# A change to a kernel

A Trainium2 kernel in Tile. Each change is traced through the code before it is run; then its result is given, and at the end why.

## The inputs

From the reference program:

~~~python
kernel_name = 'mk_macaron_d1_jaxref_r8_b32a26'
_drawn_inputs = setup_inputs
def setup_inputs(seed: int=0):
    np.random.seed(seed)
    _w = jnp.asarray
    def _L0_attn_setup():
        import jax, jax.numpy as jnp
        import numpy as np
        D_MODEL = 256
        N_HEADS = 16
        HEAD_DIM = D_MODEL // N_HEADS
        ROPE_THETA = 10000.0
        BATCH = 2
        SEQ_LEN = 256
        def _apply_rope(x):
            S = x.shape[2]
            inv_freq = 1.0 / ROPE_THETA ** (jnp.arange(0, HEAD_DIM, 2, dtype=jnp.float32) / HEAD_DIM)
            t = jnp.arange(S, dtype=jnp.float32)
            freqs = jnp.outer(t, inv_freq)
            cos = jnp.cos(freqs)
            sin = jnp.sin(freqs)
            x1 = x[..., 0::2]
            x2 = x[..., 1::2]
            rot = jnp.stack([x1 * cos - x2 * sin, x1 * sin + x2 * cos], axis=-1)
            return rot.reshape(x.shape)
        key = jax.random.key(seed)
        ks = jax.random.split(key, 5)
        scale = 1.0 / np.sqrt(D_MODEL)
        x = jax.random.normal(ks[0], (BATCH, SEQ_LEN, D_MODEL), dtype=jnp.float32)
        Wq = jax.random.normal(ks[1], (D_MODEL, D_MODEL), dtype=jnp.float32) * scale
        Wk = jax.random.normal(ks[2], (D_MODEL, D_MODEL), dtype=jnp.float32) * scale
        Wv = jax.random.normal(ks[3], (D_MODEL, D_MODEL), dtype=jnp.float32) * scale
        Wo = jax.random.normal(ks[4], (D_MODEL, D_MODEL), dtype=jnp.float32) * scale
        return {'x': x, 'Wq': Wq, 'Wk': Wk, 'Wv': Wv, 'Wo': Wo}
    _L0_attn_in = _L0_attn_setup()
    def _L0_ffn_setup():
        import jax, jax.numpy as jnp
        import numpy as np
        EPS = 1e-08
        def _bit_quant(w):
            scale = jnp.maximum(jnp.mean(jnp.abs(w)), EPS)
            w_ternary = jnp.clip(jnp.round(w / scale), -1.0, 1.0)
            return w + jax.lax.stop_gradient(w_ternary - w)
        key = jax.random.key(seed)
        k = jax.random.split(key, 5)
        emb, dff = (256, 1024)
        B, S = (4, 256)
        x = jax.random.normal(k[0], (B, S, emb), dtype=jnp.float32)
        w1 = jax.random.normal(k[1], (dff, emb), dtype=jnp.float32) * 0.02
        b1 = jax.random.normal(k[2], (dff,), dtype=jnp.float32) * 0.02
        w2 = jax.random.normal(k[3], (emb, dff), dtype=jnp.float32) * 0.02
        b2 = jax.random.normal(k[4], (emb,), dtype=jnp.float32) * 0.02
        return {'x': x, 'w1': w1, 'b1': b1, 'w2': w2, 'b2': b2}
    _L0_ffn_in = _L0_ffn_setup()
    _d = {'L0_attn_x': _L0_attn_in['x'], 'L0_attn_Wq': _L0_attn_in['Wq'], 'L0_attn_Wk': _L0_attn_in['Wk'], 'L0_attn_Wv': _L0_attn_in['Wv'], 'L0_attn_Wo': _L0_attn_in['Wo'], 'L0_ffn_w1': _L0_ffn_in['w1'], 'L0_ffn_b1': _L0_ffn_in['b1'], 'L0_ffn_w2': _L0_ffn_in['w2'], 'L0_ffn_b2': _L0_ffn_in['b2']}
    _x0 = _d['L0_attn_x']
    _d['L0_attn_x'] = jax.random.normal(jax.random.fold_in(jax.random.key(seed), 1), (16, 256, 256), dtype=_x0.dtype)
    del _x0
    return _d
def setup_inputs(seed=0):
    import zlib
    import numpy as np
    out = dict(_drawn_inputs(seed))
    spreads = {}
    factors = {'L0_attn_Wq': 8.0,
     'L0_attn_Wk': 8.0,
     'L0_attn_Wv': 8.0,
     'L0_attn_Wo': 8.0,
     'L0_ffn_b1': 8.0,
     'L0_ffn_b2': 200.0}
    for name, (base, spread) in spreads.items():
        noise = np.random.default_rng([zlib.crc32(name.encode()), seed]).standard_normal(out[name].shape)
        drawn = base * np.exp(spread * noise) if base else spread * noise
        out[name] = jnp.asarray(drawn.astype(out[name].dtype))
    for name, factor in factors.items():
        out[name] = (out[name] * factor).astype(out[name].dtype)
    return out
~~~

## The kernel

This version passes the check below.

~~~python
from contextlib import ExitStack
import concourse.bass as bass
import concourse.tile as tile
from concourse import mybir
from concourse.masks import make_causal_mask, make_identity
from concourse._compat import with_exitstack
FP = mybir.dt.float32
FR = mybir.dt.float32r
AF = mybir.ActivationFunctionType
ALU = mybir.AluOpType
AX = mybir.AxisListType
PSUM = bass.MemoryType.PSUM
P = 128
D = 256
KC = D // P
FF = 1024
NFC = FF // P
H = 16
HD = D // H
S = 256
LN_EPS = 1e-5
QUANT_EPS = 1e-8
MASKED = -1e30
@with_exitstack
def kernel_body(
    ctx: ExitStack,
    tc: tile.TileContext,
    x: bass.AP,
    wqkvT: bass.AP,
    woT: bass.AP,
    w1T: bass.AP,
    b1T: bass.AP,
    w2T: bass.AP,
    b2: bass.AP,
    rope_c: bass.AP,
    rope_s: bass.AP,
    out: bass.AP,
):
    nc = tc.nc
    NT = x.shape[0]
    NB = NT // S
    NTILE = NT // P
    BT = 4
    TB = BT * P
    NBLK = NT // TB
    const = ctx.enter_context(tc.tile_pool(name="const", bufs=1))
    state = ctx.enter_context(tc.tile_pool(name="state", bufs=1))
    small = ctx.enter_context(tc.tile_pool(name="small", bufs=4))
    fp = ctx.enter_context(tc.tile_pool(name="ffn", bufs=2))
    pp = ctx.enter_context(tc.tile_pool(name="proj", bufs=2))
    hp = ctx.enter_context(tc.tile_pool(name="heads", bufs=2))
    prp = ctx.enter_context(tc.tile_pool(name="probs", bufs=5))
    ps_w = ctx.enter_context(tc.tile_pool(name="ps_w", bufs=2, space=PSUM))
    ps_m = ctx.enter_context(tc.tile_pool(name="ps_m", bufs=2, space=PSUM))
    ps_mm = ctx.enter_context(tc.tile_pool(name="ps_mm", bufs=2, space=PSUM))
    w1q = const.tile([P, KC, FF], FR, name="w1q")
    w2q = const.tile([P, NFC, D], FR, name="w2q")
    wqk = const.tile([P, KC, 2, 2, 4, 2, HD], FP, name="wqk")
    wv = const.tile([P, KC, D], FP, name="wv")
    wo = const.tile([P, KC, D], FP, name="wo")
    b1_sb = const.tile([P, NFC], FP, name="b1_sb")
    b2_sb = const.tile([P, D], FP, name="b2_sb")
    cos_sb = const.tile([P, 2, HD], FP, name="cos_sb")
    sin_sb = const.tile([P, 2, HD], FP, name="sin_sb")
    xs = [state.tile([P, BT, D], FP, name=f"x_{i}") for i in range(NBLK)]
    flat1, flat2 = (state.tile([P, 2 * FF], FP, name=f"w_{n}") for n in range(2))
    w1 = flat1.rearrange("p (k f) -> p k f", k=KC)
    w2 = flat2.rearrange("p (k d) -> p k d", k=NFC)
    def load_x(i, t0=0, t1=BT, queue=nc.sync):
        rows = slice(i * TB + t0 * P, i * TB + t1 * P)
        queue.dma_start(
            out=xs[i][:, t0:t1, :], in_=x[rows, :].rearrange("(n p) d -> p n d", p=P)
        )
    for t, queue in ((0, nc.sync), (2, nc.scalar)):
        load_x(0, t, t + 2, queue)
    for k, queue in enumerate((nc.sync, nc.scalar)):
        queue.dma_start(out=w1[:, k, :], in_=w1T[k * P : (k + 1) * P, :])
    nc.sync.dma_start(out=b1_sb, in_=b1T)
    nc.sync.dma_start(out=w2, in_=w2T.rearrange("(k p) d -> p k d", p=P))
    nc.sync.dma_start(out=b2_sb, in_=b2.to_broadcast([P, D]))
    for i in range(1, NBLK):
        load_x(i)
    for k in range(KC):
        rows = slice(k * P, (k + 1) * P)
        nc.sync.dma_start(out=wv[:, k, :], in_=wqkvT[rows, 2 * D :])
        for at in range(0, 2 * D, 4 * HD):
            n, j, e = at // D, at // P % 2, at // (4 * HD) % 2
            nc.sync.dma_start(
                out=wqk[:, k, n, j, :, e, :],
                in_=wqkvT[rows, at : at + 4 * HD].rearrange("p (r d) -> p r d", d=HD),
            )
    nc.sync.dma_start(out=wo, in_=woT.rearrange("(k p) f -> p k f", p=P))
    nc.sync.dma_start(out=cos_sb, in_=rope_c.rearrange("(c p) d -> p c d", p=P))
    nc.sync.dma_start(out=sin_sb, in_=rope_s.rearrange("(c p) d -> p c d", p=P))
    ident = const.tile([P, P], FP, name="ident")
    make_identity(nc, ident)
    averaging = const.tile([P, P], FP, name="averaging")
    nc.gpsimd.memset(averaging, 1.0 / (D * FF))
    mask_q = const.tile([P, S], FP, name="mask_q")
    nc.gpsimd.memset(mask_q[:, 0:P], 0.0)
    make_causal_mask(nc, mask_q[:, P:S], mask_val=MASKED)
    mask_k = const.tile([P, P], FP, name="mask_k")
    nc.gpsimd.memset(mask_k, 0.0)
    nc.gpsimd.affine_select(
        out=mask_k,
        in_=mask_k,
        compare_op=ALU.is_ge,
        fill=MASKED,
        base=0,
        pattern=[[1, P]],
        channel_multiplier=-1,
    )
    power = const.tile([P, BT], FP, name="power")
    nc.gpsimd.memset(power, -0.5)
    warm = const.tile([P, 1], FP, name="warm")
    nc.scalar.activation(warm, power[:, 0:1], AF.Gelu)
    vals = [state.tile([P, 2, H, 32], FP, name=f"vals_{i}") for i in range(2)]
    for v in vals:
        nc.gpsimd.memset(v, 0.0)
        nc.gpsimd.memset(v[:, :, :, HD : HD + 1], 1.0)
    maxes = [state.tile([P, 2, 2, P], FP, name=f"maxes_{i}") for i in range(2)]
    for v in maxes:
        nc.gpsimd.memset(v, 0.0)
    mv = [state.tile([P, NTILE, 2], FP, name=f"mv_{i}") for i in range(3)]
    rstd = [state.tile([P, NTILE], FP, name=f"rstd_{i}") for i in range(3)]
    class InOrder:
        def __init__(self, engine):
            self.engine = engine
        def __getattr__(self, name):
            def traced(*args, **kwargs):
                return tc.keep_in_program_order(getattr(self.engine, name)(*args, **kwargs))
            return traced
    tensor, vector, scalar, gpsimd, sync = (
        InOrder(engine) for engine in (nc.tensor, nc.vector, nc.scalar, nc.gpsimd, nc.sync)
    )
    def tokens(n):
        return xs[n // BT][:, n % BT, :]
    def stats(ln, n):
        st = small.tile([P, 6], FP, name="st")
        vector.bn_stats(st, tokens(n))
        vector.bn_aggr(mv[ln][:, n, :], st)
    def finish_stats(ln, first, n):
        var = small.tile([P, BT], FP, name="var")
        gpsimd.tensor_scalar(
            var[:, 0:n], mv[ln][:, first : first + n, 1], LN_EPS, 1.0, ALU.add, ALU.mult
        )
        gpsimd.tensor_tensor(
            rstd[ln][:, first : first + n], var[:, 0:n], power[:, 0:n], ALU.pow
        )
    def normalize(ln, n, to, engine=None):
        (engine or vector).tensor_scalar(
            to,
            tokens(n),
            mv[ln][:, n, 0:1],
            rstd[ln][:, n : n + 1],
            ALU.subtract,
            ALU.mult,
        )
    half = [small.tile([P, 2], FP, name=f"half_{n}", bufs=1) for n in range(2)]
    totals = [small.tile([P, 2], FP, name=f"totals_{n}", bufs=1) for n in range(2)]
    def sizes(n):
        for k in range(2):
            part = (flat1, flat2)[n][:, k * FF : (k + 1) * FF]
            total = totals[n][:, k : k + 1]
            if n == 0 and k == 0:
                vector.tensor_reduce(total, part, AX.X, ALU.add, apply_absolute_value=True)
            else:
                size = w2q[:, k * NFC // 2 : (k + 1) * NFC // 2, :]
                scalar.activation(
                    size.rearrange("p k d -> p (k d)"), part, AF.Abs, accum_out=total
                )
    def threshold(n):
        mean = ps_mm.tile([P, 1], FP, name="mm")
        for k in range(2):
            total = totals[n][:, k : k + 1]
            tensor.matmul(mean, averaging, total, start=(k == 0), stop=(k == 1))
        for k, factor in enumerate((0.5, -0.5)):
            vector.tensor_scalar(
                half[n][:, k : k + 1], mean, QUANT_EPS, factor, ALU.max, ALU.mult
            )
    def signs(n, of):
        w, to = of((w1, w2)[n]), of((w1q, w2q)[n])
        vector.tensor_scalar(to, w, half[n][:, 1:2], None, ALU.is_lt)
        vector.scalar_tensor_tensor(
            to, w, half[n][:, 0:1], to.bitcast(FP), ALU.is_gt, ALU.subtract
        )
    cosT = const.tile([P, S], FP, name="cosT")
    sinT = const.tile([P, S], FP, name="sinT")
    own = [const.tile([P, 1], FP, name=f"own_{e}") for e in range(2)]
    one = [const.tile([P, 1], FP, name=f"one_{e}") for e in range(2)]
    def make_tables():
        tp = ps_mm.tile([P, 2, S], FP, name="mm")
        for n, table in enumerate((cos_sb, sin_sb)):
            wide = small.tile([P, 2, P // HD, HD], FP, name="wide", bufs=2)
            gpsimd.tensor_copy(wide, table.unsqueeze(2).to_broadcast([P, 2, P // HD, HD]))
            for c in range(2):
                tensor.transpose(
                    tp[:, n, c * P : (c + 1) * P],
                    wide[:, c, :, :].rearrange("p h d -> p (h d)"),
                    ident,
                )
        scalar.copy(cosT, tp[:, 0, :])
        scalar.copy(sinT, tp[:, 1, :])
        columns = ident.rearrange("p (r e d) -> p r e d", e=2, d=HD)
        for e in range(2):
            vector.tensor_reduce(own[e], columns[:, :, e, :], AX.XY, ALU.add)
            vector.tensor_reduce(one[e], columns[:, :, 1 - e, 0:1], AX.XY, ALU.add)
    LATE = 2
    def ffn(ln, after):
        xn, xnT, hT, ys = {}, {}, {}, {}
        def measure(i):
            if ln == 0:
                for t in range(BT):
                    stats(0, i * BT + t)
                finish_stats(0, i * BT, BT)
        def prepare(i, engine=None):
            xn[i] = fp.tile([P, BT, D], FP, name="xn", bufs=1)
            for t in range(BT):
                normalize(ln, i * BT + t, xn[i][:, t, :], engine)
            xnT[i] = [fp.tile([P, KC, TB], FR, name=f"xnT_{n}") for n in range(2)]
        def add_bias(i):
            gpsimd.tensor_add(xs[i], xs[i], b2_sb.unsqueeze(1).to_broadcast([P, BT, D]))
        def turn_in(i, k):
            tp = ps_mm.tile([P, TB], FP, name="mm")
            for t in range(BT):
                tensor.transpose(
                    tp[:, t * P : (t + 1) * P], xn[i][:, t, k * P : (k + 1) * P], ident
                )
            high, rest = (xnT[i][n][:, k, :] for n in range(2))
            scalar.copy(high, tp)
            return lambda: vector.tensor_sub(rest, tp, high.bitcast(FP))
        first = {}
        def up_first(i, f):
            h = first[i, f] = ps_m.tile([P, TB], FP, name="m")
            for n in range(2):
                for k in range(KC):
                    tensor.matmul(
                        h,
                        w1q[:, k, f * P : (f + 1) * P],
                        xnT[i][n][:, k, :],
                        start=(n == 0 and k == 0),
                        stop=(n == 1 and k == KC - 1),
                    )
        def up(i, f):
            if (i, f) not in first:
                up_first(i, f)
            h = first.pop((i, f))
            high = fp.tile([P, TB], FR, name="h_high", bufs=LATE + 3)
            rest = fp.tile([P, TB], FR, name="h_rest", bufs=LATE + 3)
            whole = fp.tile([P, TB], FP, name="h_whole", bufs=3)
            scalar.activation(high, h, AF.Gelu, bias=b1_sb[:, f : f + 1])
            scalar.activation(whole, h, AF.Gelu, bias=b1_sb[:, f : f + 1])
            engine = gpsimd if f in (1, 3, 5) and not (ln == 0 and i == NBLK - 1) else vector
            engine.tensor_sub(rest, whole, high.bitcast(FP))
            hT[i, f] = (high, rest)
        def down(i, f):
            if f == 0 and ln == 2 and i == NBLK - 1:
                ys[i] = [ps_mm.tile([P, 2, D], FP, name="mm") for t in range(0, BT, 2)]
            elif f == 0:
                y = ps_w.tile([P, BT, D], FP, name="w")
                ys[i] = [y[:, t : t + 2, :] for t in range(0, BT, 2)]
            parts = hT.pop((i, f))
            order = [(t, n) for t in range(BT) for n in range(2)]
            if ln == 2 and (i, f) == (NBLK - 1, NFC - 1):
                order = [(t, n) for n in range(2) for t in range(BT)]
            for t, n in order:
                tensor.matmul(
                    ys[i][t // 2][:, t % 2, :],
                    parts[n][:, t * P : (t + 1) * P],
                    w2q[:, f, :],
                    start=(f == 0 and n == 0 and t % 2 == 0),
                    stop=(f == NFC - 1 and n == 1 and t % 2 == 1),
                )
            if f == NFC - 1:
                for t in range(0, BT, 2):
                    xt = xs[i][:, t : t + 2, :]
                    vector.scalar_tensor_tensor(
                        xt, ys[i][t // 2], 0.5, xt, ALU.mult, ALU.add
                    )
                for t in range(0, BT, 2):
                    after(i, t)
        def begin():
            measure(0)
            if ln == 0:
                sizes(0)
            prepare(0)
            if ln == 0:
                threshold(0)
                signs(0, lambda w: w[:, :, 0 : FF // 2])
            for k in range(KC):
                turn_in(0, k)()
            if ln == 0:
                signs(0, lambda w: w[:, :, FF // 2 :])
                sizes(1)
        def step(u):
            i, f = divmod(u, NFC)
            if i < NBLK:
                up(i, f)
                if ln == 0 and u == 0:
                    threshold(1)
                if ln == 0 and u in (0, 3):
                    part = slice(0, NFC // 2) if u == 0 else slice(NFC // 2, NFC)
                    signs(1, lambda w: w[:, part, :])
                if ln == 0 and u == 4:
                    gpsimd.tensor_scalar(b2_sb, b2_sb, 0.5, 0.0, ALU.mult, ALU.add)
                if u == 1:
                    measure(1)
                if ln == 0 and f >= 4 and i + 2 < NBLK:
                    stats(0, (i + 2) * BT + f - 4)
                    if f == NFC - 1:
                        finish_stats(0, (i + 2) * BT, BT)
                if i + 1 < NBLK and (ln, i) != (2, 0):
                    if f == 3:
                        prepare(i + 1)
                    if f in (5, 6):
                        turn_in(i + 1, f - 5)()
                if f == (1 if i == NBLK - 1 else 6):
                    add_bias(i)
            if u >= LATE:
                down(*divmod(u - LATE, NFC))
            if ln == 0 and u == 2 * NFC + 2:
                make_tables()
            if ln == 0 and u < (NBLK - 1) * NFC and later:
                later.pop(0)()
        return begin, step, prepare, turn_in, up_first
    FFN_STEPS = NBLK * NFC + LATE
    later = []
    def after_first(i, t):
        todo = [lambda n=n: stats(1, i * BT + t + n) for n in range(2)]
        if t == BT - 2:
            todo.append(lambda: finish_stats(1, i * BT, BT))
        later.extend(todo)
    xn_a, xnT, qT, kT, o, oT, y_a = {}, {}, {}, {}, {}, {}, {}
    pT, sums = {}, {}
    raw, pair = (
        [flat1[:, at : at + 2 * S].rearrange("p (n s) -> p n s", n=2) for at in range(k, k + 4 * S, 2 * S)]
        for k in (0, 4 * S)
    )
    qk = [flat2[:, at : at + 2 * S].rearrange("p (n s) -> p n s", n=2) for at in (0, 2 * S)]
    def ready_x(b, engine=gpsimd):
        xn_a[b] = pp.tile([P, 2, D], FP, name="xn_a", bufs=1)
        for c in range(2):
            normalize(1, 2 * b + c, xn_a[b][:, c, :], engine)
    def turn_x(b):
        tp = ps_mm.tile([P, KC, S], FP, name="mm")
        for k in range(KC):
            for c in range(2):
                tensor.transpose(
                    tp[:, k, c * P : (c + 1) * P], xn_a[b][:, c, k * P : (k + 1) * P], ident
                )
        xnT[b] = pp.tile([P, KC, S], FP, name="xnT_a", bufs=3)
        scalar.copy(xnT[b], tp)
    def project_qk(b, j):
        to = ps_mm.tile([P, 2, S], FP, name="mm")
        for n in range(2):
            for k in range(KC):
                tensor.matmul(
                    to[:, n, :],
                    wqk[:, k, n, j].rearrange("p r e d -> p (r e d)"),
                    xnT[b][:, k, :],
                    start=(k == 0),
                    stop=(k == KC - 1),
                )
        scalar.copy(raw[j], to)
        for n in range(2):
            sync.dma_start(out=pair[j][n::2], in_=raw[j][1 - n :: 2])
    def rotate(b, j, *parts):
        if 0 in parts:
            gpsimd.tensor_mul(qk[j], raw[j], cosT.unsqueeze(1).to_broadcast([P, 2, S]))
        if 1 in parts:
            gpsimd.tensor_mul(pair[j], pair[j], sinT.unsqueeze(1).to_broadcast([P, 2, S]))
        if 2 in parts:
            gpsimd.tensor_add(qk[j], qk[j], pair[j])
    def spread(b, j, e):
        if (j, e) == (0, 0):
            qT[b] = hp.tile([P, 4, S], FP, name="qT", bufs=3)
            kT[b] = hp.tile([P, 4, S], FP, name="kT", bufs=3)
        g = 2 * j + e
        scalar.activation(qT[b][:, g, :], qk[j][:, 0, :], AF.Identity, scale=own[e])
        scalar.activation(
            kT[b][:, g, :], qk[j][:, 1, :], AF.Identity, bias=one[e], scale=own[e]
        )
    def project_v(b, c):
        v = ps_mm.tile([P, D], FP, name="mm")
        for k in range(KC):
            tensor.matmul(
                v,
                xnT[b][:, k, c * P : (c + 1) * P],
                wv[:, k, :],
                start=(k == 0),
                stop=(k == KC - 1),
            )
        scalar.copy(vals[b % 2][:, c, :, 0:HD], v.rearrange("p (h d) -> p h d", d=HD))
    def turn_max(b, j):
        tp = ps_mm.tile([P, S], FP, name="mm")
        for c in range(2):
            tensor.transpose(tp[:, c * P : (c + 1) * P], maxes[b % 2][:, c, j, :], ident)
        mT = hp.tile([P, S], FP, name="mT")
        scalar.copy(mT, tp)
        for e in range(2):
            rows = slice(HD * (1 - e), P, 32)
            sync.dma_start(out=qT[b][rows, 2 * j + e, :], in_=mT[rows, :])
    def scores(bw, pw, bm, pm):
        w = m = None
        if bw is not None:
            w = ps_w.tile([P, 2, 512], FP, name="w")
        if bm is not None and bw is None:
            both = ps_w.tile([P, 2, 512], FP, name="w")
            m = [both[:, j, :] for j in range(2)]
        elif bm is not None:
            m = [ps_m.tile([P, 512], FP, name="m") for j in range(2)]
        for c in range(2):
            for j in range(2):
                if w is not None:
                    h = 2 * pw + j
                    rows, g = slice(32 * (h % 4), 32 * (h % 4) + 32), h // 4
                    tensor.matmul(
                        w[:, j, c * S : S + c * P],
                        kT[bw][rows, g, c * P : (c + 1) * P],
                        qT[bw][rows, g, c * P : S],
                        start=(c == 0),
                        stop=(c == 1),
                    )
                if m is not None:
                    h = 2 * pm + j
                    rows, g = slice(32 * (h % 4), 32 * (h % 4) + 32), h // 4
                    tensor.matmul(
                        m[j][:, c * P : c * P + (c + 1) * P],
                        qT[bm][rows, g, c * P : (c + 1) * P],
                        kT[bm][rows, g, 0 : (c + 1) * P],
                        start=(c == 0),
                        stop=(c == 1),
                    )
        if m is not None:
            for j in range(2):
                h = 2 * pm + j
                at = 32 * (h % 4) + HD * (1 - h // 4 % 2)
                for c in range(2):
                    cols = (c + 1) * P
                    vector.tensor_tensor_reduce(
                        out=pp.tile([P, S], FP, name="masked")[:, 0:cols],
                        in0=m[j][:, c * P : c * P + cols],
                        in1=mask_q[:, S - cols : S],
                        scale=-1.0,
                        scalar=-MASKED,
                        op0=ALU.add,
                        op1=ALU.min,
                        accum_out=maxes[bm % 2][:, c, h // 8, at : at + 1],
                    )
        def weigh():
            at = w.rearrange("p h (d w) -> p h d w", w=2 * P)[:, :, :, 0:P]
            mask = mask_k.unsqueeze(1).unsqueeze(1).to_broadcast([P, 2, 2, P])
            vector.tensor_add(at, at, mask)
            pT[bw, pw] = prp.tile([P, 2, S + P], FP, name="pT")
            scalar.activation(pT[bw, pw], w[:, :, 0 : S + P], AF.Exp, scale=HD**-0.5)
        return weigh if w is not None else lambda: None
    def attend(b, half):
        av = ps_mm.tile([P, 2, S], FP, name="mm")
        for n in range(2):
            g = 2 * half + n
            for c in range(2):
                for r in range(4):
                    tensor.matmul(
                        av[32 * r : 32 * r + 32, n, c * P : S],
                        vals[b % 2][:, c, 4 * g + r, :],
                        pT[b, 2 * g + r // 2][:, r % 2, c * S : S + c * P],
                        start=(c == 0),
                        stop=(c == 1),
                    )
        sums[b, half] = pp.tile([P, 2, S], FP, name="avs")
        scalar.copy(sums[b, half], av)
    def divide(b, half):
        if half == 0:
            o[b] = pp.tile([P, 2, H, HD], FP, name="o")
        tp = ps_mm.tile([P, 2, 8, 32], FP, name="mm")
        for c in range(2):
            for n in range(2):
                tensor.transpose(
                    tp[:, c, 4 * n : 4 * n + 4, :].rearrange("p h d -> p (h d)"),
                    sums[b, half][:, n, c * P : (c + 1) * P],
                    ident,
                )
        inv = pp.tile([P, 2, 8, 1], FP, name="inv")
        vector.reciprocal(inv, tp[:, :, :, HD : HD + 1])
        vector.tensor_mul(
            o[b][:, :, 8 * half : 8 * half + 8, :],
            tp[:, :, :, 0:HD],
            inv.to_broadcast([P, 2, 8, HD]),
        )
    def turn_out(b):
        tp = ps_mm.tile([P, KC, S], FP, name="mm")
        for k in range(KC):
            for c in range(2):
                tensor.transpose(
                    tp[:, k, c * P : (c + 1) * P],
                    o[b][:, c, 8 * k : 8 * k + 8, :].rearrange("p h d -> p (h d)"),
                    ident,
                )
        oT[b] = pp.tile([P, KC, S], FP, name="oT")
        scalar.copy(oT[b], tp)
    def project_out(b):
        y = y_a[b] = ps_mm.tile([P, 2, D], FP, name="mm")
        for c in range(2):
            for k in range(KC):
                tensor.matmul(
                    y[:, c, :],
                    oT[b][:, k, c * P : (c + 1) * P],
                    wo[:, k, :],
                    start=(k == 0),
                    stop=(k == KC - 1),
                )
    def add_out(b):
        at = 2 * b % BT
        xt = xs[2 * b // BT][:, at : at + 2, :]
        vector.tensor_add(xt, y_a[b], xt)
    def last_stats(b):
        for c in range(2):
            stats(2, 2 * b + c)
        finish_stats(2, 2 * b, 2)
    VALUES = {0: (8, 10), 1: (5, 7), NB - 1: (1, 3)}
    def slot(b, p, more=lambda: None):
        bw, bm = (n if 0 <= n < NB else None for n in (b - 1, b))
        up, now, past, last = (n if 0 <= n < NB else None for n in (b + 1, b, b - 1, b - 2))
        if p == 0 and 0 <= b - 3 < NB:
            add_out(b - 3)
        weigh = scores(bw, p, bm, p ^ 1)
        if p == 0 and last is not None:
            attend(last, 1)
        if p == 1 and past is not None:
            turn_max(past, 1)
        if p == 5:
            if now is not None:
                turn_max(now, 0)
            if last is not None:
                turn_out(last)
        for n, at in ((past, p + 8), (now, p)):
            slots = VALUES.get(n, (2, 6))
            if n is not None and at in slots:
                project_v(n, slots.index(at))
        if p in (1, 3) and up is not None:
            project_qk(up, p // 2)
        if p in (2, 3, 4, 5) and up is not None:
            rotate(up, p // 2 - 1, *((1, 2) if p % 2 else (0,)))
        if p == 4 and past is not None:
            attend(past, 0)
        if p == 6 and b + 2 < NB:
            turn_x(b + 2)
        if p == 7:
            if last is not None and b < NB - 1:
                project_out(last)
            if b + 3 < NB:
                ready_x(b + 3)
            if up is not None:
                spread(up, 0, 0)
        more()
        weigh()
        if p == 2 and last is not None:
            divide(last, 1)
        if p == 5 and past is not None:
            divide(past, 0)
        if p == 0 and 0 <= b - 3 < NB:
            last_stats(b - 3)
        for n, at in ((up, {7: (0, 1)}), (now, {2: (1, 0), 3: (1, 1)})):
            if n is not None and p in at:
                spread(n, *at[p])
        if b >= 1 and p % 2 == 1 and later:
            later.pop(0)()
    head = {
        38: lambda: ready_x(0, vector),
        40: lambda: turn_x(0),
        41: lambda: ready_x(1, vector),
        42: lambda: project_qk(0, 0),
        44: lambda: rotate(0, 0, 0),
        45: lambda: turn_x(1),
        46: lambda: project_qk(0, 1),
        47: lambda: rotate(0, 0, 1),
        48: lambda: rotate(0, 0, 2),
        50: lambda: (rotate(0, 1, 0), spread(0, 0, 0)),
        52: lambda: (rotate(0, 1, 1), spread(0, 0, 1)),
        55: lambda: rotate(0, 1, 2),
        56: lambda: ready_x(2, vector),
    }
    HEAD = 59
    begin, step, *_ = ffn(0, after_first)
    begin()
    for u in range(FFN_STEPS):
        step(u)
        head.get(u, lambda: None)()
        if u >= HEAD:
            slot(0, u - HEAD)
    for p in range(FFN_STEPS - HEAD, 8):
        slot(0, p)
    for b in range(1, NB - 1):
        for p in range(8):
            slot(b, p)
    def store(i, t):
        parts = [(t, 2, nc.sync)]
        if (i, t) == (NBLK - 1, BT - 2):
            parts = [(t, 1, nc.sync), (t + 1, 1, nc.scalar)]
        for at, n, queue in parts:
            rows = slice(i * TB + at * P, i * TB + (at + n) * P)
            queue.dma_start(
                out=out[rows, :].rearrange("(n p) d -> p n d", p=P), in_=xs[i][:, at : at + n, :]
            )
    begin, step, prepare, turn_in, up_first = ffn(2, store)
    rest = []
    for p in range(8):
        made = []
        slot(NB - 1, p, lambda: made.append(turn_in(0, p - 5)) if p in (5, 6) else None)
        for do in rest:
            do()
        rest = made
        if p == 0:
            prepare(0, gpsimd)
    a, z = NB - 2, NB - 1
    ahead = {
        0: lambda: project_out(NB - 3),
        3: lambda: up_first(0, 0),
    }
    behind = {
        0: lambda: (add_out(NB - 3), turn_max(z, 1), prepare(1, gpsimd)),
        1: lambda: attend(a, 1),
        3: lambda: (divide(a, 1), last_stats(NB - 3)),
        4: lambda: (up_first(0, 1), turn_out(a)),
        5: lambda: attend(z, 0),
        6: lambda: project_out(a),
        7: lambda: (add_out(a), divide(z, 0), last_stats(a)),
    }
    for p in range(8):
        weigh = scores(z, p, None, None)
        ahead.get(p, lambda: None)()
        weigh()
        behind.get(p, lambda: None)()
    tail = [
        lambda: (turn_in(1, 0)(), attend(z, 1)),
        lambda: (turn_in(1, 1)(), divide(z, 1)),
        lambda: turn_out(z),
        lambda: project_out(z),
        lambda: (add_out(z), last_stats(z)),
    ]
    for u in range(FFN_STEPS):
        step(u)
        if u < len(tail):
            tail[u]()
def _rope_tables():
    import numpy as np
    inv_freq = (
        1.0 / np.float32(10000.0) ** (np.arange(0, HD, 2, dtype=np.float32) / np.float32(HD))
    ).astype(np.float32)
    freqs = np.outer(np.arange(S, dtype=np.float32), inv_freq).astype(np.float32)
    cos, sin = np.cos(freqs), np.sin(freqs)
    c = np.stack([cos, cos], axis=-1).reshape(S, HD)
    s = np.stack([-sin, sin], axis=-1).reshape(S, HD)
    return np.ascontiguousarray(c, np.float32), np.ascontiguousarray(s, np.float32)
def kernel(**inputs):
    import numpy as np
    import concourse.bacc as bacc
    from concourse.bass_utils import run_bass_kernel_spmd
    a = {name: np.asarray(v) for name, v in inputs.items()}
    x = a["L0_attn_x"]
    rope_c, rope_s = _rope_tables()
    arrays = {
        "x": x.reshape(-1, D),
        "wqkvT": np.concatenate(
            [a["L0_attn_Wq"].T, a["L0_attn_Wk"].T, a["L0_attn_Wv"].T], axis=1
        ),
        "woT": a["L0_attn_Wo"].T,
        "w1T": a["L0_ffn_w1"].T,
        "b1T": a["L0_ffn_b1"].reshape(NFC, P).T,
        "w2T": a["L0_ffn_w2"].T,
        "b2": a["L0_ffn_b2"].reshape(1, D),
        "rope_c": rope_c,
        "rope_s": rope_s,
    }
    arrays = {f"in_{name}_dram": np.ascontiguousarray(v) for name, v in arrays.items()}
    nc = bacc.Bacc("TRN2", target_bir_lowering=False, num_devices=1)
    args = [
        nc.dram_tensor(name, v.shape, mybir.dt.from_np(v.dtype), kind="ExternalInput").ap()
        for name, v in arrays.items()
    ]
    args.append(nc.dram_tensor("out_0_dram", (x.shape[0] * S, D), FP, kind="ExternalOutput").ap())
    with tile.TileContext(nc) as tc:
        kernel_body(tc, *args)
    r = run_bass_kernel_spmd(nc, [arrays], core_ids=[0])
    return r.results[0]["out_0_dram"].reshape(x.shape)
~~~

## The check

Each version is built for the chip and then run in the instruction-level simulator with its race detector on. The run must end, and the outputs must be finite and agree with the reference within bounds. A version can fail by a data race, a semaphore race, a deadlock, NaN or inf, wrong values, a read of memory that it has not written, or a refusal by the build. The simulator fills memory that was never written with NaN and refuses most reads of bytes that still belong to an earlier tile. Tile gives a tile its slot at its first write; tiles of one tag take their slots in the order in which the code first writes them, while other ready work may be reordered; a deadlock over slots is found when the kernel is built.

## Change 1, to the kernel above

~~~diff
--- before.py
+++ after.py
@@ -49,7 +49,7 @@
     fp = ctx.enter_context(tc.tile_pool(name="ffn", bufs=2))
     pp = ctx.enter_context(tc.tile_pool(name="proj", bufs=2))
     hp = ctx.enter_context(tc.tile_pool(name="heads", bufs=2))
-    prp = ctx.enter_context(tc.tile_pool(name="probs", bufs=5))
+    prp = ctx.enter_context(tc.tile_pool(name="probs", bufs=6))
     ps_w = ctx.enter_context(tc.tile_pool(name="ps_w", bufs=2, space=PSUM))
     ps_m = ctx.enter_context(tc.tile_pool(name="ps_m", bufs=2, space=PSUM))
     ps_mm = ctx.enter_context(tc.tile_pool(name="ps_mm", bufs=2, space=PSUM))
@@ -230,8 +230,8 @@
             scalar.copy(high, tp)
             return lambda: vector.tensor_sub(rest, tp, high.bitcast(FP))
         first = {}
-        def up_first(i, f):
-            h = first[i, f] = ps_m.tile([P, TB], FP, name="m")
+        def up_first(i, f, to=None):
+            h = first[i, f] = ps_m.tile([P, TB], FP, name="m") if to is None else to
             for n in range(2):
                 for k in range(KC):
                     tensor.matmul(
@@ -615,25 +615,30 @@
     a, z = NB - 2, NB - 1
     ahead = {
         0: lambda: project_out(NB - 3),
-        3: lambda: up_first(0, 0),
+        1: lambda: turn_max(z, 1),
     }
     behind = {
-        0: lambda: (add_out(NB - 3), turn_max(z, 1), prepare(1, gpsimd)),
-        1: lambda: attend(a, 1),
-        3: lambda: (divide(a, 1), last_stats(NB - 3)),
-        4: lambda: (up_first(0, 1), turn_out(a)),
-        5: lambda: attend(z, 0),
-        6: lambda: project_out(a),
-        7: lambda: (add_out(a), divide(z, 0), last_stats(a)),
+        0: lambda: add_out(NB - 3),
+        1: lambda: prepare(1, gpsimd),
+        2: lambda: attend(a, 1),
+        3: lambda: up_first(0, 0),
+        4: lambda: (divide(a, 1), last_stats(NB - 3)),
+        5: lambda: (up_first(0, 1), turn_out(a)),
+        6: lambda: (turn_in(1, 0)(), attend(z, 0)),
+        7: lambda: (turn_in(1, 1)(), project_out(a), add_out(a), divide(z, 0), last_stats(a)),
     }
     for p in range(8):
         weigh = scores(z, p, None, None)
         ahead.get(p, lambda: None)()
         weigh()
         behind.get(p, lambda: None)()
+    more = ps_w.tile([P, 2, TB], FP, name="w")
+    for f in range(2):
+        up_first(0, 2 + f, more[:, f, :])
     tail = [
-        lambda: (turn_in(1, 0)(), attend(z, 1)),
-        lambda: (turn_in(1, 1)(), divide(z, 1)),
+        lambda: attend(z, 1),
+        lambda: None,
+        lambda: divide(z, 1),
         lambda: turn_out(z),
         lambda: project_out(z),
         lambda: (add_out(z), last_stats(z)),
~~~

### Trace

1. The diff by hunk.
- `prp` goes from `bufs=5` to `bufs=6`: tag `pT`, [P,2,384] fp32, 3072 bytes per slot.
- `up_first` takes `to=None`; with `to`, no `m` tile is taken from `ps_m`.
- `ahead`/`behind`: `turn_max(z, 1)` moves to p=1, `prepare(1, gpsimd)` to p=1, `attend(a, 1)` to p=2, `up_first` to p=3 and p=5, `attend(z, 0)` to p=6, and both `turn_in(1, k)` to p=6 and p=7. Touched, among others: tags `mm`, `m`, `pT`, `avs`, `xn`, `xnT_n`.
- `more` is a new `ps_w` tile of two banks, filled by `up_first(0, 2)` and `up_first(0, 3)`.
- `tail` loses the `turn_in` calls and has six entries.

2. SBUF total in bytes per partition, small tiles rounded to 32.
- const: w1q 8192, w2q 8192, wqk 4096, wv and wo 4096, b1 32, b2 1024, cos_sb and sin_sb 256, ident, averaging and the masks 2560, cosT and sinT 2048, power, warm, own and one 192. Sum 30688.
- state: xs 8·4096, flats 16384, vals 8192, maxes 4096, mv 768, rstd 384. Sum 62592.
- small: 128 + 128 + 128 + 2048 = 2432.
- ffn: xn 4096, xnT 16384, h_high and h_rest 20480, h_whole 6144. Sum 47104.
- proj: 2048 + 6144 + 2048 + 4096 + 4096 + 128 + 4096 = 22656.
- heads: 12288 + 12288 + 2048 = 26624.
- probs: 6·3072 = 18432.

The total is 210528. The Trainium skill's SBUF page gives about 208 KiB usable, so about 2,300 bytes remain. It fits, narrowly. PSUM is unchanged: 2·2 + 2 + 2 = 8 banks.

3. `to` and `more`. `more` is [P, 2, 512] fp32, so `more[:, f, :]` is exactly one 2 KiB bank. Each `up_first` starts with `start=(n == 0 and k == 0)`. Does the second start clear the first sum's bits? The PSUM page confines the clear to the bank written, and the two groups lie in different banks. `up` finds keys (0,2) and (0,3) in `first` and pops them; both Gelu activations read the slice. `slot`'s parameter `more` is local, so the new name does not leak into it.

4. Slots of tag `w`. The order is w(z,0) … w(z,7), `more`, then y for block 0 at u=2. `more` takes w(z,6)'s slot, freed by exp(z,6). y takes w(z,7)'s, freed by exp(z,7). Block 1's y at u=10 takes `more`'s slot, whose last readers are the activations of `up(0,3)` at u=3. Nothing circular.

5. Slots of tag `m`. With `bm` None, `scores` takes none after slot z. (0,0) and (0,1) take both slots, freed by the reductions of slot z. The next is `up_first(0,4)` in step 4, which takes (0,0)'s slot, read in step 0. Closed by `first.pop`.

6. Slots of `pT`: is there a deadlock? With six slots the order is a2 a3 a4 a5 a6 a7 z0 z1 z2.
- z0 takes a2's slot and z1 a3's, both freed by `attend(a, 0)` in slot z, p=4.
- z2 takes a4's slot. Its reader `attend(a, 1)` stands in `behind[2]`, after `weigh()` of p=2. So ACT holds exp(z,2) until PE has run `attend(a, 1)`.

Does PE wait on that exp? Before the attend, PE runs `scores(z, 2)`, which needs w(z,0), freed by exp(z,0). The attend needs an `mm` slot. From p=0 the `mm` order is #1 `project_out(NB-3)`, #2 `turn_max`, #3 `attend(a,1)`. #3 takes #1's slot, freed by `add_out(NB-3)` on DVE at p=0, and #2's copy precedes exp(z,1) on ACT. PE proceeds, the exp follows, and then the copy to `sums[a,1]`. No cycle.

7. The next wrap: z3, z4 and z5 take a5, a6 and a7, all freed at p=2. z6 takes z0's slot, freed by `attend(z, 0)` in `behind[6]`, after `weigh()` of p=6. There, `turn_in(1, 0)()` stands before the attend. Its `scalar.copy(high, tp)` queues on ACT behind exp(z,6), and its `tensor_sub` on DVE waits for that copy. Does the attend need that bank back? The `mm` order continues #4 `divide(a,1)`, #5 `turn_out(a)`, #6 `turn_in(1,0)`, #7 `attend(z,0)`. #6 takes #4's slot (DVE finished at p=4). #7 takes #5's slot, freed by the copy to `oT[a]` on ACT at p=5, which precedes exp(z,6). So #7 does not need #6's release. PE runs the transposes, then the attend; exp(z,6), copy of `high`, copy of `sums[z,0]` and DVE's subtraction follow. Had a third `mm` tile stood between them, the cycle would close; the code has none.

8. p=7: `scores(z, 7)` needs w(z,5), free after exp(z,5). z7 takes z1's slot, freed by the same attend. DVE's mask add for z7 comes after the `tensor_sub` of step 7, which completes. `mm` #8 `turn_in(1,1)` takes #6's slot, #9 `project_out(a)` takes #7's (ACT copy of sums), #10 `divide(z,0)` takes #8's after its `tensor_sub`. In the tail #11 `attend(z,1)` takes #9's after `add_out(a)`, and #12 `divide(z,1)` takes #10's. All the releasing readers are traced earlier.

9. Moved data. Is `turn_max(z, 1)` early enough? It writes `qT[z]` groups 2 and 3. `scores(z, p)` reads group h // 4 with h = 2p + j, so group 2 first at p=4; p=1 precedes it. Its input, the maxima of heads 8 to 15, comes from slot z, p=4 to 7.

10. `prepare(1, gpsimd)` at p=1 writes the single `xn` slot after `turn_in(0, 1)`'s transposes in slot z, p=6. `turn_in(1, k)` reads it at p=6 and p=7, before `prepare(2)` at step 11. `xnT[1]` takes the second of two slots beside `xnT[0]`. The normalized `xs[1]` gets its bias only in `add_bias(1)` at step 14, later.

11. Chains. `divide(a, 1)` at p=4 follows `attend(a, 1)` at p=2; `turn_out(a)` p=5; `project_out(a)` and `add_out(a)` p=7, then `last_stats(a)`. For z: attend u=0, divide u=2, `turn_out` u=3, project u=4, add and stats u=5. Block 7 is normalized at step 51. `avs` holds two: sums[a,1] is read at p=4, sums[z,0] at p=7, sums[z,1] at u=2. `o` and `oT` with two slots each suffice.

12. Weighing. Space fits by about 2,300 bytes, and operands and order hold. The riskiest new access is exp(z,6) into z0's slot with `turn_in(1, 0)()` ahead of `attend(z, 0)`; it is closed by `scalar.copy(oT[b], tp)` at p=5, which frees the attend's bank before that exp. The forecast is that the version passes; the remaining doubt is a deadlock over slots or space.

Verdict before the run: it passes the check (chance of passing: 89 in 100).

### Result

The version passed the check.

## Why change 1 passed

A near version deadlocked:

~~~text
DeadlockException: Deadlock detected!
Tile pT_6861 (needed by I-6862, InstActivation from kernel.py::131) is waiting for a slot of tag 'pT' (without tag= or offset=, a tile's tag is its name) of pool 'probs' (bufs=5); all of that tag's slots are held by pT_6765, pT_6781, pT_6796, pT_6823, pT_6836.
Tile mm_6890 (needed by I-6891, InstMatmult from kernel.py::131) is waiting for a slot of tag 'mm' (without tag= or offset=, a tile's tag is its name) of pool 'ps_mm' (bufs=2); all of that tag's slots are held by mm_6868, mm_6883.
If the tiles on a line above must be live at the same time, raise bufs= for their tag or give some of them another tag.
[cut]
~~~

From that version to this one:

~~~diff
--- before.py
+++ after.py
@@ -50,5 +50,5 @@
     pp = ctx.enter_context(tc.tile_pool(name="proj", bufs=2))
     hp = ctx.enter_context(tc.tile_pool(name="heads", bufs=2))
-    prp = ctx.enter_context(tc.tile_pool(name="probs", bufs=5))
+    prp = ctx.enter_context(tc.tile_pool(name="probs", bufs=6))
     ps_w = ctx.enter_context(tc.tile_pool(name="ps_w", bufs=2, space=PSUM))
     ps_m = ctx.enter_context(tc.tile_pool(name="ps_m", bufs=2, space=PSUM))
~~~

The likeliest break is exp(z,6), the Exp `scalar.activation` of `scores(z, 6, None, None)`. With `bufs=6` it reuses the `pT` slot of z0, which `attend(z, 0)` in `behind[6]` frees only later in the code. That attend's `mm` tile takes the slot of `turn_out(a)`, emptied by `scalar.copy(oT[b], tp)` at p=5, ahead of exp(z,6) on ScalarE, whose instructions this kernel holds in code order with `tc.keep_in_program_order`. So the attend runs and frees z0.

With `bufs=5` the wrap comes one tile earlier. Counting ids from the code, `pT_6861` is z5 and the five holders are z0 to z4. `mm_6868` is `turn_out(a)`, `mm_6883` is `turn_in(1, 0)`, `mm_6890` is `attend(z, 0)`. Exp(z,5) waits for the attend. The attend waits for an `mm` slot. Neither holder is freed before a ScalarE copy written after exp(z,5) has run; that of `turn_in(1, 0)` also needs the `vector.tensor_sub` that follows its copy. The cycle closes, as the message shows; only `prp`'s `bufs=` differs.

In the earlier kernel, which passed with five slots, `attend(z, 0)` stood at p=5 with no `turn_in(1, 0)` before it, so its `mm` tile took the slot of `divide(a, 1)`, emptied by VectorE at p=3; the copy of `turn_out(a)`, at p=4, also stood ahead of exp(z,5).

The rule, from the code and the message: what frees a waiting tile's slot must not need work queued behind that wait.

On a chip. No chip run of this version is shown, and a pass in the simulator leaves that open.

The trace in hindsight. The forecast was right. Step 7 decided it: it placed z6 on z0's slot, put `attend(z, 0)` on the `mm` slot of `turn_out(a)`, and found the freeing copy ahead of exp(z,6). Step 6's count for z2 and `attend(a, 1)` holds as well.

Recounted, the SBUF total is 210528 bytes, about 2,300 under about 212,800, and the `mm` order #1 to #12 agrees with the code.

The result settles the doubts left open in step 12, slots and space. The near version's message confirms the cycle that step 7 tested for, met one tile earlier with five slots.

To carry over. When a schedule change moves a freeing reader such as `attend` later or puts another PSUM tile before it, number the tiles of both tags and check that the copies releasing its PSUM slot stand ahead of the activation that waits for it on the same in-order engine.
